# A change to a kernel

A Trainium2 kernel in raw Bass. Each change is traced through the code before it is run; then its result is given, and at the end why.

## The inputs

From the reference program:

~~~python
kernel_name = 'mk_perceiver_d2_seqx_r2_b8dc39'
~~~

The reference program's inputs, by name, type and shape:

~~~text
x: float32 [4, 128, 512]
ctx_1024: float32 [4, 2048, 512]
mask_1_bf0: bool [1]
L0_xattn_W1: float32 [512, 512]
L0_xattn_b1: float32 [512]
L0_xattn_W2: float32 [512, 512]
L0_xattn_b2: float32 [512]
L0_xattn_W3: float32 [512, 512]
L0_attn_beta: float32 [16]
L0_attn_Wq: float32 [512, 512]
L0_attn_bq: float32 [512]
L0_attn_Wk: float32 [512, 512]
L0_attn_bk: float32 [512]
L0_attn_Wv: float32 [512, 512]
L0_attn_bv: float32 [512]
L0_attn_Wo: float32 [512, 512]
L0_attn_bo: float32 [512]
L0_ffn_Wg: float32 [8, 512]
L0_ffn_W1: float32 [8, 1024, 512]
L0_ffn_W2: float32 [8, 1024, 512]
L0_ffn_W3: float32 [8, 512, 1024]
L1_xattn_Wq: float32 [512, 512]
L1_xattn_Wk: float32 [512, 512]
L1_xattn_Wv: float32 [512, 512]
L1_xattn_Wo: float32 [512, 512]
L1_attn_W_qkv: float32 [3072, 512]
L1_attn_b_qkv: float32 [3072]
L1_attn_W_o: float32 [512, 1024]
L1_attn_b_o: float32 [512]
L1_ffn_w1: float32 [2048, 512]
L1_ffn_b1: float32 [2048]
L1_ffn_w2: float32 [512, 2048]
L1_ffn_b2: float32 [512]
~~~

## The kernel

This version passes the check below. Parts that the changes do not touch are left out, as marked.

~~~python
from contextlib import ExitStack
import concourse.bass as bass
from concourse import mybir
from concourse.alu_op_type import AluOpType as ALU
ACT = mybir.ActivationFunctionType
AX = mybir.AxisListType.X
F32 = mybir.dt.float32
F32R = mybir.dt.float32r
BF16 = mybir.dt.bfloat16
P = 128
D = 512
KC = D // P
NB = 4
T = NB * P
# ... lines 15 to 20 left out
H0, DH0 = 16, 32
H1, DH1 = 16, 64
DQ = H1 * DH1
FF = 2048
FC = FF // P
KB = 256
# ... lines 27 to 30 left out
def build(nc, a, out, stages=LAST):
    ctx = ExitStack()
    with ctx:
        def sb(name, shape, dt=F32):
            return ctx.enter_context(nc.sbuf_tensor(name, shape, dt))
        def sem(name):
            return ctx.enter_context(nc.semaphore(name))
        X = sb("X", [P, NB, D])
        Y = sb("Y", [P, NB, D])
        XT = sb("XT", [P, KC, T])
        BI = sb("BI", [P, 8 * KB])
        FA = sb("FA", [P, 104 * KB])
        RA = sb("RA", [P, 64 * KB], F32R)
        ident = sb("ident", [P, P])
        identb = sb("identb", [P, P], BF16)
        caus = sb("caus", [P, P])
        ones = sb("ones", [P, P])
        rev8 = sb("rev8", [P, NE])
        st = sb("st", [P, NB, 6])
        mv = sb("mv", [P, NB, 2])
# ... lines 51 to 56 stand in the diff
        TB = (4, 5, 7, 4)
        def bank(i, n=1):
            return PS[:, 512 * i:512 * (i + n)]
        def fa(kb, n):
            return FA[:, kb * KB:(kb + n) * KB]
        def ra(kb, n):
            return RA[:, kb * KB:(kb + n) * KB]
        def v3(ap, n):
            return ap.rearrange("p (a n) -> p a n", a=n)
# ... lines 66 to 75 left out
        a_qp = v3(BI[:, :], KC)
        b_w = [v3(fa(8 * i, 8), KC) for i in range(4)]
        b_z = v3(fa(32, 16), 8)
# ... lines 79 to 84 stand in the diff
        c_wg = fa(30, 1)[:, 0:KC * NE].rearrange("p (k e) -> p k e", k=KC)
        c_xh, c_xl = v3(ra(0, 8), KC), v3(ra(8, 8), KC)
        c_wh = [v3(ra(16 + 12 * i, 6), 3) for i in range(2)]
# ... lines 88 to 96 left out
        d_pt = v3(BI[:, :], 16)
# ... lines 98 to 102 left out
        d_cl = [v3(ra(24 + 16 * i, 8), KC) for i in range(2)]
        d_rx = sb("d_rx", [P, D])
        g_ = sb("per_token", [P, 192])
        e_w = [v3(fa(16 * i, 16), KC) for i in range(3)]
        e_qt, e_kt = v3(fa(48, 16), 8), v3(fa(64, 16), 8)
        e_v = v3(fa(80, 16), NB)
        e_wo = v3(fa(0, 16), 8)
        e_e = v3(fa(16, 32), 64)
        e_zt = v3(fa(48, 16), 8)
        def e_head(g, j):
            return 8 * (g // 2) + 2 * j + g % 2
        def e_place(h):
            return 8 * (h // 8) + 4 * (h % 2) + h % 8 // 2
        e_nm, e_rs, e_ri = g_[:, 0:64], g_[:, 64:128], g_[:, 128:192]
        QC = 2048
        NQ = D * FF // P // QC
# ... lines 119 to 141 left out
        ln_done = sem("ln_done")
# ... lines 143 to 167 left out
        x_added = sem("x_added")
        bw_landed = [sem(f"b_w{i}_landed") for i in range(4)]
        bb_landed = sem("b_b_landed")
        b_p = sem("b_p")
        b_zq = sem("b_zq")
        b_beta = sem("b_beta")
        b_zs = sem("b_zs")
        b_u = sem("b_u")
# ... lines 176 to 181 stand in the diff
        c_diff = sem("c_diff")
        c_e = sem("c_e")
        c_xhd = sem("c_xh_done")
# ... lines 185 to 222 left out
        ew_landed = [sem(f"e_w{i}_landed") for i in range(4)]
        eb_landed = sem("e_b_landed")
        e_pj = sem("e_pj")
        e_eva = sem("e_eva")
        e_evd = sem("e_evd")
        e_s = sem("e_s")
        e_m = sem("e_m")
# ... lines 230 to 236 left out
        fb_landed = sem("f_b_landed")
# ... lines 238 to 259 left out
        def _(sp):
            sp.dma_start(X[:, :, :], a["x"].rearrange("b p d -> p b d")).then_inc(x_landed, 16)
# ... lines 262 to 276 left out
            if stages >= 2:
# ... lines 278 to 281 left out
                for i, name in enumerate(("l0a_bq", "l0a_bk", "l0a_bv", "l0a_bo")):
                    sp.dma_start(BI[:, D * i:D * (i + 1)], a[name].partition_broadcast(P)).then_inc(bb_landed, 16)
                sp.dma_start(sm[:, 64:80], a["beta"].partition_broadcast(P)).then_inc(bb_landed, 16)
            if stages >= 3:
                sp.wait_ge(b_p, 12)
# ... lines 287 to 290 left out
                with sp.Fori(1, NE * UE // NST) as q:
                    for j in range(NST):
                        sp.wait_ge(c_lo3, q * NST + (j - NST + 1))
                        sp.dma_start(c_st[j].unsqueeze(1), a["moe_w"][bass.ds(q * NST + j, 1)].rearrange(
                            "u p a n -> p u a n")).then_inc(c_landed[j], 16)
            if stages >= 4:
# ... lines 297 to 299 left out
                with sp.Fori(1, NB * NCH // 2) as q:
                    for j in range(2):
                        sp.wait_ge(d_lo, q * 2 + (j - 1))
                        sp.dma_start(d_st[j].unsqueeze(1), a["ctx_t"][bass.ds(q * 2 + j, 1)].rearrange(
                            "u p a n -> p u a n")).then_inc(d_landed[j], 16)
                sp.wait_ge(d_s, 4 * H0 * NB + AHEAD)
                sp.dma_start(d_wo, a["l1x_w"][3]).then_inc(dw_landed[3], 16)
            if stages >= 5:
                sp.wait_ge(d_lo, NB * NCH)
                sp.dma_start(e_w[0], a["l1a_w"][0]).then_inc(ew_landed[0], 16)
                sp.wait_ge(proj_done, 12)
                for i in range(1, 3):
                    sp.dma_start(e_w[i], a["l1a_w"][i]).then_inc(ew_landed[i], 16)
                sp.dma_start(BI[:, 0:DQ], a["l1a_bv"].partition_broadcast(P)).then_inc(eb_landed, 16)
                sp.dma_start(BI[:, DQ:DQ + D], a["l1a_bo"].partition_broadcast(P)).then_inc(eb_landed, 16)
                sp.wait_ge(e_pj, 8)
                sp.dma_start(e_wo, a["l1a_wo"]).then_inc(ew_landed[3], 16)
            if stages >= 6:
                sp.dma_start(f_b1, a["l1f_b1"].partition_broadcast(P)).then_inc(fb_landed, 16)
                sp.dma_start(d_rx[:, :], a["l1f_b2"].partition_broadcast(P)).then_inc(fb_landed, 16)
                sp.wait_ge(d_pj, 8 * NCH * NB)
                for i in range(2):
                    sp.dma_start(f_wb[i], wq[i]).then_inc(fw_landed[i], 16)
                for t in range(NB):
                    sp.wait_ge(x_added, 16 + t + 1)
                    sp.dma_start(out[t], X[:, t, :]).then_inc(out_stored, 16)
                sp.wait_ge(out_stored, 16 * NB)
                return
            sp.wait_ge(x_added, 4 * stages if stages < 3 else 4 * (stages - 1))
            if stages == 3:
                sp.wait_ge(c_acc, NE + AHEAD)
            sp.dma_start(out.rearrange("b p d -> p b d"), X[:, :, :]).then_inc(out_stored, 16)
            sp.wait_ge(out_stored, 16)
        @block.gpsimd
        def _(pool):
            pool.memset(ident[:, :], 0.0).then_inc(const_step, 1)
            pool.memset(caus[:, :], 0.0).then_inc(const_step, 1)
# ... lines 337 to 340 left out
            pool.affine_select(out=ident[:, :], in_=ident[:, :], compare_op=ALU.not_equal, fill=1.0, base=0,
                               pattern=[[-1, P]], channel_multiplier=1).then_inc(const_step, 1)
            pool.affine_select(out=caus[:, :], in_=caus[:, :], compare_op=ALU.is_ge, fill=NEG, base=0,
# ... lines 344 to 349 stand in the diff
                steps = [0]
                def q_link(ins):
                    steps[0] += 1
                    ins.then_inc(q_step, 1)
                    pool.wait_ge(q_step, steps[0])
                def q_load(k):
                    i, part = k // NQ, slice(QC * (k % NQ), QC * (k % NQ + 1))
# ... lines 357 to 361 left out
                for k in range(2 * NQ):
                    pool.wait_ge(q_landed[k % 3], 16 * (k // 3 + 1))
                    for f in range(2):
# ... lines 365 to 367 left out
                        q_link(pool.tensor_scalar(q_abs, w, 0.0, 2.0, ALU.max, ALU.mult))
                        q_link(pool.tensor_tensor(q_acc if first else q_abs, q_abs, w, ALU.subtract))
                        if not first:
                            q_link(pool.tensor_tensor(q_acc, q_acc, q_abs, ALU.add))
                    if k + 3 < 2 * NQ:
                        q_load(k + 3)
                    if k % NQ == NQ - 1:
                        n, i = half // 2, k // NQ
                        while n:
                            dst = q_acc[:, 0:n] if n > 1 else sm[:, 200 + i:201 + i]
                            q_link(pool.tensor_tensor(dst, q_acc[:, 0:n], q_acc[:, n:2 * n], ALU.add))
# ... lines 379 to 402 left out
            if stages >= 4:
# ... lines 404 to 409 left out
                with pool.Fori(0, NB) as b:
                    pool.wait_ge(d_s, b * (4 * H0) + AHEAD)
                    for j in range(4):
                        dst = d_qz.rearrange("p (g j) n -> p g j n", j=4)[32 * j:32 * j + 32, :, j, :]
                        pool.tensor_copy(dst, Y[32 * j:32 * j + 32, :, bass.ds(b * P, P)]).then_inc(d_qzd, 1)
        N_CONST = 1 + NE + 2
        @block.tensor
        def _(pe):
            for signal in (c_h, c_y, d_s):
                pe.sem_inc(signal, AHEAD)
            def turn_tokens(n):
                for t in range(NB):
                    pe.wait_ge(ln_done, NB * n + t + 1)
# ... lines 423 to 428 left out
            def gemm(dst, lhs, rhs, k):
                for i in range(k):
                    last = pe.matmul(dst, lhs(i), rhs(i), start=(i == 0), stop=(i == k - 1))
                return last
# ... lines 433 to 451 left out
            for oc in range(KC):
                gemm(bank(4 + oc), lambda i: a_wa[:, i, P * oc:P * (oc + 1)], lambda i: XT[:, i, :], KC).then_inc(a_q, 1)
            pe.wait_ge(a_qev, 4)
            pe.wait_ge(aw_landed[1], 16)
            for oc in range(KC):
                gemm(bank(oc), lambda i: a_wb[:, i, P * oc:P * (oc + 1)], lambda i: a_qt[:, i, :], KC).then_inc(a_qpd, 1)
# ... lines 458 to 463 left out
            def a_scores(b):
                for c in range(NCH):
# ... lines 466 to 468 left out
                    gemm(bank(c), lambda i: a_qp[:, i, P * b:P * (b + 1)], lambda i: a_ct[c][:, i, :], KC).then_inc(a_s, 1)
# ... lines 470 to 501 left out
            if stages >= 2:
                turn_tokens(1)
                wait_xt(1)
                for m in range(3):
                    pe.wait_ge(bw_landed[m], 16)
                    for t in range(NB):
                        n = 4 * m + t
                        if m == 1:
                            pe.wait_ge(x_added, t + 1)
                        if m == 2:
                            pe.wait_ge(b_zq, t + 1)
                        gemm(bank(n % 8), lambda i: XT[:, i, P * t:P * (t + 1)], lambda i: b_w[m][:, i, :], KC) \
                            .then_inc(b_p, 1)
# ... lines 515 to 520 left out
            if stages >= 3:
# ... lines 522 to 539 left out
                def c_out(u, j):
# ... lines 541 to 543 left out
                    for t in range(NB):
                        tk = slice(P * t, P * (t + 1))
# ... lines 546 to 561 left out
            if stages >= 4:
# ... lines 563 to 569 left out
                def d_project(b, first):
                    for c in range(NCH):
                        s = c % 2
                        pe.wait_ge(d_lo, b * NCH + (c + 1))
                        for j in range(4):
                            for m in range(2):
# ... lines 576 to 578 left out
                                elif n == 0:
                                    pe.wait_ge(d_exp, b * (4 * H0) + AHEAD)
# ... lines 581 to 590 left out
                def score(b, h, c):
                    if h:
                        pe.wait_ge(d_exp, b * (4 * H0) + (4 * (h - 1) + c + 1) + AHEAD)
                    pe.matmul(bank(c), d_qz[:, h, :], d_kt[:, h // 4, CH * c:CH * (c + 1)],
                              start=True, stop=True).then_inc(d_s, 1)
                def turn(b, h, g):
                    pe.wait_ge(d_exp, b * (4 * H0) + (4 * h + g + 1) + AHEAD)
                    if g == 3:
                        pe.wait_ge(d_pte, b * (2 * H0) + (2 * h + 1) + AHEAD)
                    else:
                        pe.wait_ge((d_pto, d_pto, d_pte)[g], b * (2 * H0) + 2 * h + AHEAD)
# ... lines 602 to 605 left out
                def mix(b, h, g):
                    r, q = 32 * (h % 4), P * (h // 4)
                    pe.wait_ge(d_pto if g % 2 else d_pte, b * (2 * H0) + (2 * h + g // 2 + 1) + AHEAD)
# ... lines 609 to 622 left out
                with pe.Fori(0, NB) as b:
# ... lines 624 to 627 left out
                    for h in range(H0):
# ... lines 629 to 636 left out
                    mix(b, H0 - 2, 3)
                    turn_and_mix(b, H0 - 1)
                    mix(b, H0 - 1, 3)
                    pe.wait_ge(d_rxd, b + 1)
                    for g in range(KC):
                        last = pe.transpose(bank(7)[:, P * g:P * (g + 1)], d_rx[:, P * g:P * (g + 1)], ident[:, :])
# ... lines 643 to 646 left out
            if stages >= 5:
                pe.wait_ge(x_added, 12)
                turn_tokens(4)
                wait_xt(4)
                for m in range(2):
                    pe.wait_ge(ew_landed[m], 16)
                    for oc in range(8):
                        n = 8 * m + oc
                        if m:
                            pe.wait_ge(e_evd if oc % 2 else e_eva, oc // 2 + 1)
# ... lines 657 to 683 stand in the diff
                        r = 64 * (h % 2)
                        last = pe.matmul(bank(h // 2)[r:r + 64, P * b:P * (b + 1)], e_v[:, b, DH1 * h:DH1 * (h + 1)],
                                         e_e[:, H1 * b + e_place(h), :], start=True, stop=True)
                last.then_inc(e_z, 1)
                pe.wait_ge(e_zev, 4)
                pe.wait_ge(e_zevd, 4)
                pe.wait_ge(ew_landed[3], 16)
                project_out(e_wo, 8, src=e_zt, first=4)
            if stages >= 6:
# ... lines 693 to 701 left out
                for t in range(NB):
                    if t >= 2:
                        pe.wait_ge(f_hd, t - 1)
                    for f in range(4):
                        last = gemm(bank(4 * (t % 2) + f), lambda i: f_yt[:, i, P * t:P * (t + 1)],
# ... lines 707 to 717 left out
                def f_down(t):
                    pe.wait_ge(f_hta, t + 1)
                    pe.wait_ge(f_htd, t + 1)
                    if t >= 2:
                        pe.wait_ge(x_added, 16 + t - 1)
# ... lines 723 to 730 left out
        def _(act):
# ... lines 732 to 736 left out
            def take_root(t=slice(0, NB)):
                roots[0] += 1
                act.wait_ge(root_asked, roots[0])
                act.activation(root[:, t], rstd[:, t], ACT.Sqrt).then_inc(root_done, 1)
            def xt_chunks(n):
                act.wait_ge(ln_turned, n + 1)
                for c in range(2):
                    copy(XT[:, c, :], bank(c)).then_inc(xt_act, 1)
            def out_chunks(n):
                act.wait_ge(o_turned, n + 1)
                for c in range(2):
                    copy(XT[:, c, :], bank(c)).then_inc(o_act, 1)
# ... lines 749 to 751 left out
            for oc in range(KC):
                act.wait_ge(a_q, oc + 1)
                act.activation(a_qt[:, oc, :], bank(4 + oc), ACT.Identity, bias=b1c[:, oc:oc + 1]).then_inc(a_qev, 1)
# ... lines 755 to 757 left out
            for b in range(NB):
# ... lines 759 to 761 left out
                for f in range(2):
                    act.activation(a_p[:, 1024 * f:1024 * (f + 1)], bank(2 * f, 2), ACT.Exp, bias=sm[:, 8 + b:9 + b],
# ... lines 764 to 768 left out
            if stages >= 2:
# ... lines 770 to 772 left out
                act.activation(sm[:, 80:96], sm[:, 64:80], ACT.Exp).then_inc(b_beta, 1)
                for m in range(2):
                    hf = slice(2048 * m, 2048 * (m + 1))
                    act.wait_ge(b_zs, m + 1)
# ... lines 777 to 784 stand in the diff
            if stages >= 3:
                take_root()
                xt_chunks(2)
                act.wait_ge(xt_act, 6)
                act.wait_ge(xt_dve, 6)
                copy(c_xh, XT[:, :, :]).then_inc(c_xhd, 1)
                act.wait_ge(c_diff, 1)
                act.activation(sm[:, 120:124], sm[:, 116:120], ACT.Exp).then_inc(c_e, 1)
# ... lines 793 to 812 left out
                if stages >= 4:
                    d_split_weights(1)
                c_expert(NE - 1, True)
            if stages >= 4:
# ... lines 817 to 830 left out
                for oc in range(KC):
                    act.wait_ge(d_q, oc + 1)
                    copy(Y[:, oc, :], bank(4 + oc)).then_inc(d_qev, 1)
                def d_batch(b, final):
# ... lines 835 to 843 left out
                    for h in range(H0):
                        if h:
                            evac(b, h - 1, 0)
                        act.wait_ge(d_nb, b * H0 + (h + 1))
                        if h >= 2:
                            act.wait_ge(d_t, b * (4 * H0) + 4 * (h - 1))
                        for c in range(NCH):
                            act.activation(d_p[h % 2][:, CH * c:CH * (c + 1)], bank(c), ACT.Exp,
                                           bias=sm[:, 128 + h % 2:129 + h % 2], scale=float(DH0) ** -0.5,
# ... lines 853 to 860 left out
                    evac(b, H0 - 1, 0)
                    evac(b, H0 - 1, 2)
                def evac(b, h, g):
                    act.wait_ge(d_t, b * (4 * H0) + (4 * h + g + 1))
# ... lines 865 to 868 left out
            if stages >= 5:
# ... lines 870 to 872 left out
                for m in range(2):
                    for oc in range(0, 8, 2):
                        n = 8 * m + oc
                        act.wait_ge(e_pj, n + 1)
                        act.activation((e_qt, e_kt)[m][:, oc, :], bank((4 + n) % 8), ACT.Identity,
                                       bias=(bqc, bkc)[m][:, oc:oc + 1]).then_inc(e_eva, 1)
                for i in range(64):
                    act.wait_ge(e_mx, i // 4 + 1)
                    act.activation(e_e[:, i, :], e_e[:, i, :], ACT.Exp, bias=e_nm[:, i:i + 1],
                                   accum_out=e_rs[:, i:i + 1]).then_inc(e_exp, 1)
                act.wait_ge(e_z, 1)
                for i in range(0, 8, 2):
                    copy(e_zt[:, i, :], bank(i)).then_inc(e_zev, 1)
            if stages >= 6:
                take_root()
# ... lines 888 to 895 left out
                def f_scale(t):
                    act.activation(f_h[t], f_h[t], ACT.Copy, scale=rstd[:, t:t + 1]).then_inc(f_hr, 1)
                def f_integer(t):
# ... lines 899 to 901 left out
                    act.activation(f_hb[t % 2], f_h[t], ACT.Copy, bias=-MAGIC).then_inc(f_hbd, 1)
# ... lines 903 to 917 left out
        def _(v):
# ... lines 919 to 921 left out
            def link(ins):
                count[0] += 1
                ins.then_inc(dve, 1)
                v.wait_ge(dve, count[0])
            roots = [0]
            def inverse_root(ins, t=slice(0, NB)):
                roots[0] += 1
                ins.then_inc(root_asked, 1)
                v.wait_ge(root_done, roots[0])
                x, y, z = rstd[:, t], root[:, t], rtmp[:, t]
                link(v.reciprocal(y, y))
                link(v.tensor_tensor(z, y, y, ALU.mult))
# ... lines 934 to 965 stand in the diff
                    v.tensor_copy(XT[:, c, :], bank(c)).then_inc(xt_dve, 1)
            def out_chunks(n):
                v.wait_ge(o_turned, n + 1)
                for c in range(2, 4):
                    v.tensor_copy(XT[:, c, :], bank(c)).then_inc(o_dve, 1)
            def add_projection(n, first=4):
# ... lines 972 to 980 stand in the diff
                v.tensor_copy(a_qp[:, oc, :], bank(oc)).then_inc(a_qpe_dve, 1)
            v.wait_ge(a_qb, 1)
            v.tensor_copy(sm[:, 0:4], bank(4)[:, 0:4]).then_inc(a_qpe_dve, 1)
            v.wait_ge(a_qpe_dve, 3)
            def a_take(b):
                link(v.tensor_tensor(sm[:, 24 + b:25 + b], sm[:, 16 + 2 * b:17 + 2 * b],
                                     sm[:, 17 + 2 * b:18 + 2 * b], ALU.add))
                link(v.reciprocal(sm[:, 28 + b:29 + b], sm[:, 24 + b:25 + b]))
                v.wait_ge(a_pv, 4 * (b + 1))
                v.tensor_scalar(a_ao[:, b, :], bank(4), sm[:, 28 + b:29 + b], None, ALU.mult).then_inc(a_o, 1)
            for b in range(NB):
# ... lines 992 to 995 left out
                link(v.tensor_scalar(sm[:, 40 + b:41 + b], sm[:, 32 + 2 * b:33 + 2 * b], sm[:, 33 + 2 * b:34 + 2 * b],
                                     sm[:, b:b + 1], ALU.max, ALU.add))
                v.tensor_scalar(sm[:, 8 + b:9 + b], sm[:, 40 + b:41 + b], sm[:, b:b + 1], -1.0 / 32,
                                ALU.subtract, ALU.mult).then_inc(a_nb, 1)
# ... lines 1000 to 1008 left out
            if stages >= 2:
                layernorm(1)
# ... lines 1011 to 1013 left out
                link(v.tensor_scalar(sm[:, 96:112], sm[:, 80:96], float(DH0) ** 0.5, None, ALU.mult))
                link(v.reciprocal(sm[:, 80:96], sm[:, 96:112]))
# ... lines 1016 to 1044 stand in the diff
                den = b_s2[:, 256:320].rearrange("p (s h) -> p s h", s=4)
# ... lines 1046 to 1054 stand in the diff
                    link(v.tensor_tensor(pr[:, 0:n, :].rearrange("p a (h d) -> p a h d", h=H0),
                                         att[:, s, 0:n, :].unsqueeze(3).broadcast_to([P, n, H0, DH0]),
                                         b_v[:, 0:n, :].rearrange("p a (h d) -> p a h d", h=H0), ALU.mult))
                    link(v.tensor_reduce(b_ao[:, s, :], pr[:, 0:n, :].rearrange("p t n -> p n t"), AX, ALU.add))
                    o3 = b_ao[:, s, :].rearrange("p (h d) -> p h d", h=H0)
                    v.tensor_tensor(o3, o3, rden[:, s, :].unsqueeze(2).broadcast_to([P, H0, DH0]), ALU.mult) \
# ... lines 1061 to 1063 left out
            if stages >= 3:
                layernorm(2)
# ... lines 1066 to 1069 left out
                v.tensor_tensor(c_xl, XT[:, :, :], c_xh.bitcast(F32), ALU.subtract).then_inc(c_xld, 1)
# ... lines 1071 to 1078 left out
                def over_e(ap):
                    return ap.unsqueeze(2).broadcast_to([P, NB, NE])
                rv = rev8[:, :].unsqueeze(1).broadcast_to([P, NB, NE])
                link(v.tensor_copy(gt, bank(7)[:, 0:NB * NE].rearrange("p (t e) -> p t e", t=NB)))
                src = gt
                for i in range(2):
                    link(v.tensor_reduce(m12[i], src, AX, ALU.max))
                    link(v.tensor_tensor(oh[i], src, over_e(m12[i]), ALU.is_equal))
                    link(v.tensor_tensor(oh[i], oh[i], rv, ALU.mult))
# ... lines 1088 to 1092 left out
                v.tensor_tensor(sm[:, 116:120], m12[1], m12[0], ALU.subtract).then_inc(c_diff, 1)
# ... lines 1094 to 1100 left out
                def c_low12(u, k):
                    v.wait_ge(c_hi12, u + 1)
                    v.tensor_tensor(c_wl[k % 2][:, 0:2, :], c_st[k % NST][:, 0:2, :],
                                    c_wh[k % 2][:, 0:2, :].bitcast(F32), ALU.subtract).then_inc(c_lo12, 1)
                def c_low3(u, k):
                    v.wait_ge(c_hi3, u + 1)
                    v.tensor_tensor(c_wl[k % 2][:, 2, :], c_st[k % NST][:, 2, :],
                                    c_wh[k % 2][:, 2, :].bitcast(F32), ALU.subtract).then_inc(c_lo3, 1)
                def c_unit(e, j, final=False):
# ... lines 1110 to 1115 left out
                    v.tensor_tensor(c_tt, c_sg, bank(2 * s), ALU.mult).then_inc(c_t, 1)
                    v.wait_ge(c_t, u + 1 + AHEAD)
                    v.tensor_tensor(c_g, c_tt, bank(2 * s + 1), ALU.mult).then_inc(c_gd, 1)
# ... lines 1119 to 1121 left out
                    v.tensor_tensor(c_gl[s], c_g, c_gh[s].bitcast(F32), ALU.subtract).then_inc(c_gld, 1)
                def c_accumulate(e):
                    v.wait_ge(c_y, e * UE + UE + AHEAD)
                    for t in range(NB):
                        last = v.scalar_tensor_tensor(X[:, t, :], bank(4 + t), wt[:, t, bass.ds(e, 1)], X[:, t, :],
                                                      ALU.mult, ALU.add)
                    last.then_inc(c_acc, 1)
                    v.wait_ge(c_acc, e + 1 + AHEAD)
                def d_low_weights(i):
                    v.wait_ge(d_whd, 2 - i)
                    v.tensor_tensor(d_wl[i], d_ws[i], d_wh[i].bitcast(F32), ALU.subtract).then_inc(d_wld, 1)
# ... lines 1133 to 1138 left out
                if stages >= 4:
                    d_low_weights(1)
                for j in range(1, UE):
                    c_unit(NE - 1, j, final=(j == UE - 1))
                c_accumulate(NE - 1)
            if stages >= 4:
# ... lines 1145 to 1151 stand in the diff
                d_low(1, 1)
                def evac(b, h, g):
                    v.wait_ge(d_t, b * (4 * H0) + (4 * h + g + 1))
                    v.tensor_copy(d_pt[:, 4 * g:4 * g + 4, :], v3(bank(TB[g]), 4)).then_inc(d_pto, 1)
                def d_batch(b, final):
# ... lines 1157 to 1163 left out
                    for h in range(H0):
                        for c in range(NCH):
                            v.wait_ge(d_s, b * (4 * H0) + (4 * h + c + 1) + AHEAD)
                            v.tensor_reduce(sm[:, 130 + c:131 + c], bank(c), AX, ALU.max).then_inc(d_mx, 1)
                        v.wait_ge(d_mx, b * (5 * H0) + (5 * h + 4))
                        v.tensor_reduce(sm[:, 134:135], sm[:, 130:134], AX, ALU.max).then_inc(d_mx, 1)
                        v.wait_ge(d_mx, b * (5 * H0) + (5 * h + 5))
                        v.tensor_scalar(sm[:, 128 + h % 2:129 + h % 2], sm[:, 134:135],
                                        -float(DH0) ** -0.5, None, ALU.mult).then_inc(d_nb, 1)
# ... lines 1173 to 1177 left out
                    evac(b, H0 - 1, 1)
                    evac(b, H0 - 1, 3)
                    v.wait_ge(d_exp, b * (4 * H0) + 4 * H0 + AHEAD)
                    rs = sm[:, 136:200].rearrange("p (h c) -> p h c", c=NCH)
                    v.tensor_reduce(sm[:, 64:80], rs, AX, ALU.add).then_inc(d_sum, 1)
# ... lines 1183 to 1185 left out
                    v.tensor_copy(d_rx[:, :].rearrange("p (h d) -> p h d", h=H0),
                                  sm[:, 80:96].unsqueeze(2).broadcast_to([P, H0, DH0])).then_inc(d_rxd, 1)
                    v.wait_ge(d_rt, b + 1)
                    v.tensor_copy(d_rx[:, :], bank(7)).then_inc(d_sum, 1)
                    v.wait_ge(d_sum, b * 3 + 3)
                    v.wait_ge(d_pv, b * H0 + H0)
                    v.tensor_tensor(XT[:, :, bass.ds(b * P, P)], v3(bank(6), KC), v3(d_rx[:, :], KC), ALU.mult) \
# ... lines 1193 to 1197 left out
            if stages >= 5:
                layernorm(4, rms=1.1920929e-07)
                xt_chunks(4)
                v.wait_ge(eb_landed, 32)
                for t in range(NB):
                    last = v.tensor_tensor(X[:, t, :], X[:, t, :], BI[:, DQ:DQ + D], ALU.add)
                link(last)
                for m in range(2):
                    for oc in range(1, 8, 2):
                        n = 8 * m + oc
# ... lines 1208 to 1217 stand in the diff
                    link(v.reciprocal(e_ri[:, 16 * b:16 * (b + 1)], e_rs[:, 16 * b:16 * (b + 1)]))
                    for f in range(2):
                        v4 = e_v[:, b, D * f:D * (f + 1)].rearrange("p (j q d) -> p j q d", j=4, q=2)
# ... lines 1221 to 1233 stand in the diff
                v.wait_ge(e_z, 1)
                for i in range(1, 8, 2):
                    v.tensor_copy(e_zt[:, i, :], bank(i)).then_inc(e_zevd, 1)
                add_projection(3)
            if stages >= 6:
                layernorm(5, rms=1e-5)
                v.wait_ge(ln_done, 24)
                link(v.tensor_reduce(sm[:, 212:216], Y[:, :, :], AX, ALU.max, apply_absolute_value=True))
                def int8_scale(m, dq, dqs, n):
                    link(v.tensor_scalar(m, m, 1e-5, None, ALU.max))
                    link(v.reciprocal(dq, m))
                    v.tensor_scalar(dqs, m, 1.0 / 127.0, wmean[:, n:n + 1], ALU.mult, ALU.mult)
                    link(v.tensor_scalar(dq, dq, 127.0, None, ALU.mult))
                int8_scale(sm[:, 212:216], sm[:, 220:224], sm[:, 224:228], 0)
                for t in range(NB):
                    last = v.tensor_scalar(Y[:, t, :], Y[:, t, :], sm[:, 220 + t:221 + t], 127.0, ALU.mult, ALU.min)
# ... lines 1250 to 1263 stand in the diff
                                           ALU.mult, ALU.add).then_inc(f_hd, 1)
                def f_max(t):
                    v.wait_ge(f_gel, t + 1)
# ... lines 1267 to 1273 left out
                inverse_root(v.tensor_scalar(rstd[:, :], sm[:, 216:220], 1.0 / FF, 1e-5, ALU.mult, ALU.add))
                link(v.tensor_tensor(sm[:, 232:236], sm[:, 232:236], rstd[:, :], ALU.mult))
                v.sem_inc(f_ready, 1)
                int8_scale(sm[:, 232:236], sm[:, 244:248], sm[:, 248:252], 1)
                def f_round(t):
                    v.wait_ge(f_hr, t + 1)
                    link(v.tensor_scalar(f_h[t], f_h[t], sm[:, 244 + t:245 + t], 127.0, ALU.mult, ALU.min))
                    v.tensor_scalar(f_h[t], f_h[t], -128.0, MAGIC, ALU.max, ALU.add).then_inc(f_hc, 1)
# ... lines 1282 to 1286 left out
                def f_add(t):
                    v.wait_ge(f_m2, t + 1)
                    v.scalar_tensor_tensor(X[:, t, :], bank(4 * (t % 2) + 2), sm[:, 248 + t:249 + t], X[:, t, :],
                                           ALU.mult, ALU.add).then_inc(x_added, 1)
# ... lines 1291 to 1341 left out
~~~

## The check

Each version is built for the chip and then run in the instruction-level simulator with its race detector on. The run must end, and the outputs must be finite and agree with the reference within bounds. A version can fail by a data race, a semaphore race, a deadlock, NaN or inf, wrong values, a read of memory that it has not written, or a refusal by the build. The simulator fills memory that was never written with NaN and refuses most reads of bytes that still belong to an earlier tile. The race detector takes semaphore waits and drains, with what follows from them, as order. Queue order serves between TensorE's matmuls and transposes, except in the row-tile case below; on another engine it does not order a compute instruction's write after an earlier compute instruction's read, whatever the distance. It also counts as data races, when nothing orders them, two engines on one PSUM bank and 32-partition quadrant, reads included; two matmuls from different row tiles of one tiling mode into one bank and quadrant; and two Pool instructions in which different Q7 cores both read or both write the same 16 partitions, the cores being counted from each operand's start partition. A wait on an engine's compute instruction covers its earlier compute instructions. Most reads of SBUF or PSUM bytes last written under another tensor's name are refused, padding included.

## Change 1, to the kernel above

~~~diff
--- before.py
+++ after.py
@@ -51,6 +51,7 @@
         rstd = sb("rstd", [P, NB])
         root = sb("root", [P, NB])
         rtmp = sb("rtmp", [P, NB])
+        first_root = sb("first_root", [P, NB])
         sm = sb("sm", [P, 256])
         bcol = sb("bcol", [P, 32])
         PS = ctx.enter_context(nc.psum_tensor("PS", [P, 8 * 512], F32))
@@ -79,6 +80,7 @@
         b_v = v3(fa(48, 8), NB)
         b_s1, b_s2, b_s3 = fa(56, 16), fa(72, 16), fa(88, 16)
         b_ao = v3(fa(88, 8), NB)
+        b_qks = [v3(fa(96, 6), 3), v3(fa(64, 8), 4)]
         NST = 4
         c_st = [v3(fa(6 * i, 6), 3) for i in range(NST)]
         c_sg, c_tt, c_g = fa(24, 2), fa(26, 2), fa(28, 2)
@@ -176,6 +178,8 @@
         b_w1p = sem("b_w1p")
         b_ln = sem("b_ln")
         b_o = sem("b_o")
+        b_sp = sem("b_sp")
+        b_qk = sem("b_qk")
         cg_landed = sem("c_wg_landed")
         c_landed = [sem(f"c_w{i}_landed") for i in range(NST)]
         c_gate = sem("c_gate")
@@ -344,6 +348,12 @@
                                pattern=[[1, P]], channel_multiplier=-1).then_inc(const_ready, 1)
             pool.wait_ge(const_step, 3)
             pool.tensor_copy(identb[:, :], ident[:, :]).then_inc(const_ready, 1)
+            if stages >= 2:
+                pool.wait_ge(b_sp, 2)
+                for s in range(2, NB):
+                    n = s + 1
+                    pool.tensor_tensor(b_qks[s - 2], b_z[:, s:s + 1, :].broadcast_to([P, n, D]), b_z[:, 4:4 + n, :],
+                                       ALU.mult).then_inc(b_qk, 1)
             if stages >= 4:
                 pool.wait_ge(proj_done, 8)
             if stages >= 6:
@@ -657,27 +667,32 @@
                         gemm(bank((4 + n) % 8), lambda i: e_w[m][:, i, P * oc:P * (oc + 1)],
                              lambda i: XT[:, i, :], KC).then_inc(e_pj, 1)
                 pe.wait_ge(ew_landed[2], 16)
-                for t in range(NB):
-                    for f in range(2):
-                        n = 2 * t + f
-                        pe.wait_ge(e_evd if n % 2 else e_eva, 4 + n // 2 + 1)
-                        gemm(bank((4 + n) % 8), lambda i: XT[:, i, P * t:P * (t + 1)],
-                             lambda i: e_w[2][:, i, D * f:D * (f + 1)], KC).then_inc(e_pj, 1)
+                def e_values(n):
+                    t, f = n // 2, n % 2
+                    if n < 2:
+                        pe.wait_ge(e_evd if n else e_eva, 7)
+                    elif n >= 4:
+                        pe.wait_ge(e_evd, 8 + n - 3)
+                    gemm(bank(n % 4), lambda i: XT[:, i, P * t:P * (t + 1)],
+                         lambda i: e_w[2][:, i, D * f:D * (f + 1)], KC).then_inc(e_pj, 1)
+                e_values(0)
+                e_values(1)
                 pe.wait_ge(e_eva, 8)
                 pe.wait_ge(e_evd, 8)
                 for g in range(16):
-                    if g < 8:
-                        pe.wait_ge(e_evd, 8 + g + 1)
-                    else:
-                        pe.wait_ge(e_m, g - 8 + 1)
+                    if g >= 4:
+                        pe.wait_ge(e_m, g - 3)
                     for j in range(4):
                         b, h = g // 4, e_head(g % 4, j)
                         r = slice(64 * (h % 2), 64 * (h % 2) + 64)
                         tk = slice(P * b, P * (b + 1))
-                        last = pe.matmul(bank((4 + g) % 8)[:, P * j:P * (j + 1)], e_kt[r, h // 2, tk],
+                        last = pe.matmul(bank(4 + g % 4)[:, P * j:P * (j + 1)], e_kt[r, h // 2, tk],
                                          e_qt[r, h // 2, tk], start=True, stop=True)
                     last.then_inc(e_s, 1)
+                    if g % 2 and g < 12:
+                        e_values(2 + g // 2)
                 pe.wait_ge(e_m, 16)
+                pe.wait_ge(e_evd, 16)
                 for b in range(NB):
                     pe.wait_ge(e_vs, b + 1)
                     for h in range(H1):
@@ -777,8 +792,6 @@
                     act.activation(b_s1[:, hf], fa(32 + 8 * m, 8), ACT.Abs).then_inc(b_u, 1)
                     act.wait_ge(b_u, 2 * m + 1)
                     act.activation(b_s1[:, hf], b_s1[:, hf], ACT.Exp, scale=-1.0).then_inc(b_u, 1)
-                for m in range(2):
-                    hf = slice(2048 * m, 2048 * (m + 1))
                     act.wait_ge(b_w1p, m + 1)
                     act.activation(b_s3[:, hf], b_s2[:, hf], ACT.Ln).then_inc(b_ln, 1)
                 out_chunks(1)
@@ -934,32 +947,23 @@
                 link(v.tensor_tensor(z, z, x, ALU.mult))
                 link(v.tensor_scalar(z, z, -0.5, 1.5, ALU.mult, ALU.add))
                 link(v.tensor_tensor(x, y, z, ALU.mult))
-            def layernorm(n, rms=None):
-                for t in range(NB):
-                    last = v.bn_stats(st[:, t, :], X[:, t, :])
-                link(last)
-                for t in range(NB):
-                    last = v.bn_aggr(mv[:, t, :], st[:, t, :])
-                link(last)
+            def statistics(t):
+                link(v.bn_stats(st[:, t, :], X[:, t, :]))
+                link(v.bn_aggr(mv[:, t, :], st[:, t, :]))
+            def layernorm(n, rms=None, known=True):
+                if not known:
+                    for t in range(NB):
+                        statistics(t)
                 inverse_root(v.tensor_scalar(rstd[:, :], mv[:, :, 1], 1e-5, None, ALU.add))
-                for t in range(NB):
-                    last = v.tensor_scalar(Y[:, t, :], X[:, t, :], mv[:, t, 0:1], rstd[:, t:t + 1],
-                                           ALU.subtract, ALU.mult)
-                    if rms is None:
-                        last.then_inc(ln_done, 1)
-                if rms is None:
-                    return
-                link(last)
-                for t in range(NB):
-                    last = v.bn_stats(st[:, t, :], Y[:, t, :])
-                link(last)
-                for t in range(NB):
-                    last = v.bn_aggr(mv[:, t, :], st[:, t, :])
-                link(last)
-                link(v.tensor_tensor(rstd[:, :], mv[:, :, 0], mv[:, :, 0], ALU.mult))
-                inverse_root(v.scalar_tensor_tensor(rstd[:, :], rstd[:, :], rms, mv[:, :, 1], ALU.add, ALU.add))
-                for t in range(NB):
-                    v.tensor_scalar(Y[:, t, :], Y[:, t, :], rstd[:, t:t + 1], None, ALU.mult).then_inc(ln_done, 1)
+                if rms is not None:
+                    v.tensor_copy(first_root[:, :], rstd[:, :])
+                    link(v.tensor_tensor(rtmp[:, :], rstd[:, :], mv[:, :, 1], ALU.mult))
+                    link(v.tensor_tensor(rstd[:, :], rtmp[:, :], rstd[:, :], ALU.mult))
+                    inverse_root(v.tensor_scalar(rstd[:, :], rstd[:, :], rms, None, ALU.add))
+                    link(v.tensor_tensor(rstd[:, :], rstd[:, :], first_root[:, :], ALU.mult))
+                for t in range(NB):
+                    v.tensor_scalar(Y[:, t, :], X[:, t, :], mv[:, t, 0:1], rstd[:, t:t + 1],
+                                    ALU.subtract, ALU.mult).then_inc(ln_done, 1)
             def xt_chunks(n):
                 v.wait_ge(ln_turned, n + 1)
                 for c in range(2, 4):
@@ -972,9 +976,10 @@
                 for t in range(NB):
                     v.wait_ge(proj_done, NB * n + t + 1)
                     v.tensor_tensor(X[:, t, :], X[:, t, :], bank(first + t), ALU.add).then_inc(x_added, 1)
-                v.wait_ge(x_added, NB * (n + 1))
+                    v.wait_ge(x_added, NB * n + t + 1)
+                    statistics(t)
             v.wait_ge(x_landed, 16)
-            layernorm(0)
+            layernorm(0, known=False)
             xt_chunks(0)
             for oc in range(2, 4):
                 v.wait_ge(a_qpd, oc + 1)
@@ -1016,29 +1021,47 @@
                 for t in range(NB):
                     last = v.tensor_tensor(X[:, t, :], X[:, t, :], BI[:, 3 * D:4 * D], ALU.add)
                 link(last)
-                for m in range(2):
-                    for t in range(NB):
-                        n = 4 * m + t
-                        v.wait_ge(b_p, n + 1)
-                        v.tensor_tensor(b_z[:, n, :], bank(n), BI[:, D * m:D * (m + 1)], ALU.add).then_inc(b_zq, 1)
+                def b_add(m, t):
+                    n = 4 * m + t
+                    v.wait_ge(b_p, n + 1)
+                    v.tensor_tensor(b_z[:, n, :], bank(n), BI[:, D * m:D * (m + 1)], ALU.add).then_inc(b_zq, 1)
+                def b_scale(m):
                     v.wait_ge(b_zq, 4 * (m + 1))
                     z4 = b_z[:, 4 * m:4 * m + 4, :].rearrange("p a (h d) -> p a h d", h=H0)
                     sc = sm[:, 80:96].unsqueeze(1).unsqueeze(3).broadcast_to([P, 4, H0, DH0])
                     v.tensor_tensor(z4, z4, sc, ALU.mult).then_inc(b_zs, 1)
-                for t in range(NB):
+                def b_add_v(t):
                     v.wait_ge(b_p, 8 + t + 1)
                     v.tensor_tensor(b_v[:, t, :], bank(t), BI[:, 2 * D:3 * D], ALU.add).then_inc(b_zq, 1)
-                for m in range(2):
+                def b_one_more(m):
                     hf = slice(2048 * m, 2048 * (m + 1))
                     v.wait_ge(b_u, 2 * m + 2)
                     v.tensor_scalar(b_s2[:, hf], b_s1[:, hf], 1.0, None, ALU.add).then_inc(b_w1p, 1)
-                for m in range(2):
+                    v.wait_ge(b_w1p, m + 1)
+                    link(v.scalar_tensor_tensor(b_s1[:, hf], b_s2[:, hf], -1.0, b_s1[:, hf], ALU.add, ALU.subtract))
+                def b_softplus(m):
                     hf = slice(2048 * m, 2048 * (m + 1))
                     v.wait_ge(b_ln, m + 1)
-                    link(v.scalar_tensor_tensor(b_s2[:, hf], b_s2[:, hf], -1.0, b_s1[:, hf], ALU.add, ALU.subtract))
-                    link(v.tensor_tensor(b_s3[:, hf], b_s3[:, hf], b_s2[:, hf], ALU.subtract))
+                    link(v.tensor_tensor(b_s3[:, hf], b_s3[:, hf], b_s1[:, hf], ALU.subtract))
                     zf = fa(32 + 8 * m, 8)
-                    link(v.scalar_tensor_tensor(zf, zf, 0.0, b_s3[:, hf], ALU.max, ALU.add))
+                    v.scalar_tensor_tensor(zf, zf, 0.0, b_s3[:, hf], ALU.max, ALU.add).then_inc(b_sp, 1)
+                for t in range(NB):
+                    b_add(0, t)
+                b_scale(0)
+                b_add(1, 0)
+                b_add(1, 1)
+                b_one_more(0)
+                b_add(1, 2)
+                b_add(1, 3)
+                b_scale(1)
+                b_softplus(0)
+                b_add_v(0)
+                b_one_more(1)
+                b_add_v(1)
+                b_add_v(2)
+                b_softplus(1)
+                b_add_v(3)
+                v.wait_ge(b_sp, 2)
                 v.wait_ge(b_zq, 12)
                 pr = v3(b_s1[:, 0:2048], 4)
                 att = b_s2[:, 0:256].rearrange("p (s t h) -> p s t h", s=4, t=4)
@@ -1046,9 +1069,14 @@
                 rden = b_s2[:, 320:384].rearrange("p (s h) -> p s h", s=4)
                 for s in range(NB):
                     n = s + 1
-                    link(v.tensor_tensor(pr[:, 0:n, :], b_z[:, s:s + 1, :].broadcast_to([P, n, D]), b_z[:, 4:4 + n, :],
-                                         ALU.mult))
-                    link(v.tensor_reduce(att[:, s, 0:n, :], pr[:, 0:n, :].rearrange("p a (h d) -> p a h d", h=H0),
+                    qk = pr[:, 0:n, :]
+                    if s < 2:
+                        link(v.tensor_tensor(qk, b_z[:, s:s + 1, :].broadcast_to([P, n, D]), b_z[:, 4:4 + n, :],
+                                             ALU.mult))
+                    else:
+                        v.wait_ge(b_qk, s - 1)
+                        qk = b_qks[s - 2]
+                    link(v.tensor_reduce(att[:, s, 0:n, :], qk.rearrange("p a (h d) -> p a h d", h=H0),
                                          AX, ALU.add))
                     link(v.tensor_reduce(den[:, s, :], att[:, s, 0:n, :].rearrange("p t h -> p h t"), AX, ALU.add))
                     link(v.reciprocal(rden[:, s, :], den[:, s, :]))
@@ -1145,7 +1173,7 @@
                 def d_low(n, s):
                     v.wait_ge(d_hi, n + 1)
                     v.tensor_tensor(d_cl[s], d_st[s], d_ch[s].bitcast(F32), ALU.subtract).then_inc(d_lo, 1)
-                layernorm(3)
+                layernorm(3, known=False)
                 d_low_weights(0)
                 d_low(0, 0)
                 xt_chunks(3)
@@ -1208,10 +1236,10 @@
                         v.wait_ge(e_pj, n + 1)
                         v.tensor_scalar((e_qt, e_kt)[m][:, oc, :], bank((4 + n) % 8),
                                         (bqc, bkc)[m][:, oc:oc + 1], None, ALU.add).then_inc(e_evd, 1)
-                for n in range(8):
+                def e_add_v(n):
                     v.wait_ge(e_pj, 16 + n + 1)
                     f = n % 2
-                    v.tensor_tensor(e_v[:, n // 2, D * f:D * (f + 1)], bank((4 + n) % 8), BI[:, D * f:D * (f + 1)],
+                    v.tensor_tensor(e_v[:, n // 2, D * f:D * (f + 1)], bank(n % 4), BI[:, D * f:D * (f + 1)],
                                     ALU.add).then_inc(e_evd, 1)
                 def e_scale(b):
                     v.wait_ge(e_exp, 16 * (b + 1))
@@ -1221,13 +1249,17 @@
                         ri = e_ri[:, 16 * b + 8 * f:16 * b + 8 * f + 8].rearrange("p (q j) -> p j q", q=2)
                         last = v.tensor_tensor(v4, v4, ri.unsqueeze(3).broadcast_to([P, 4, 2, DH1]), ALU.mult)
                     last.then_inc(e_vs, 1)
+                e_add_v(0)
+                e_add_v(1)
                 for g in range(16):
                     v.wait_ge(e_s, g + 1)
                     eg = e_e[:, 4 * g:4 * g + 4, :]
-                    v.tensor_tensor(eg, v3(bank((4 + g) % 8), 4), caus[:, :].unsqueeze(1).broadcast_to([P, 4, P]),
+                    v.tensor_tensor(eg, v3(bank(4 + g % 4), 4), caus[:, :].unsqueeze(1).broadcast_to([P, 4, P]),
                                     ALU.add).then_inc(e_m, 1)
                     v.wait_ge(e_m, g + 1)
                     v.tensor_reduce(e_nm[:, 4 * g:4 * g + 4], eg, AX, ALU.max, negate=True).then_inc(e_mx, 1)
+                    if g % 2 and g < 12:
+                        e_add_v(2 + g // 2)
                     if g % 4 == 1 and g > 4:
                         e_scale(g // 4 - 1)
                 e_scale(3)
@@ -1250,14 +1282,14 @@
                 link(last)
                 link(v.tensor_scalar(Y[:, :, :], Y[:, :, :], -128.0, MAGIC, ALU.max, ALU.add))
                 v.tensor_scalar(f_yb, Y[:, :, :], MAGIC, None, ALU.subtract).then_inc(f_ybd, 1)
-                v.wait_ge(fb_landed, 32)
-                for t in range(NB):
-                    last = v.tensor_tensor(X[:, t, :], X[:, t, :], d_rx[:, :], ALU.add)
-                link(last)
                 v.wait_ge(f_yt_t, 1)
                 for i in range(2):
                     last = v.tensor_copy(f_yt[:, 2 * i:2 * i + 2, :], v3(bank(4 + i).bitcast(BF16), 2))
                 last.then_inc(f_ytd, 1)
+                v.wait_ge(fb_landed, 32)
+                for t in range(NB):
+                    last = v.tensor_tensor(X[:, t, :], X[:, t, :], d_rx[:, :], ALU.add)
+                link(last)
                 def f_take(t):
                     v.wait_ge(f_m1, t + 1)
                     v.scalar_tensor_tensor(f_h[t], bank(4 * (t % 2), 4), sm[:, 224 + t:225 + t], f_b1,
~~~

### Trace

1. Hunks in order.
- `first_root`: a new [P,4] SBUF tensor.
- `b_qks`: fa(96,6) and fa(64,8) inside FA. New semaphores `b_sp` and `b_qk`.
- Pool: waits `b_sp` 2, then makes two products into `b_qks`, each incrementing `b_qk`.
- PE stage 5: V projections become `e_values(n)` on banks n%4, scores go to banks 4+g%4, and the two are interleaved. One wait on `e_evd` 16 is added.
- ACT stage 2: the Abs/Exp and Ln loops are merged.
- DVE `layernorm`: `statistics(t)` moves into `add_projection`; the rms path is computed from the variance.
- DVE stage 2: reordered; `b_s1` holds the correction; `b_sp` increments; products for s=2,3 come from Pool.
- `layernorm(3, known=False)`.
- DVE stage 5: `e_add_v(n)` on banks n%4, interleaved with the scores.
- Stage 6: the `d_rx` addition moves after the `f_yt` copies.

2. Space and bytes of `b_qks`. The only new space is 16 bytes per partition. fa(96,6) is 1536 columns, 3x512, the tail of `b_s3`; fa(64,8) is 2048 columns, 4x512, the second half of `b_s1`. `pr` is fa(56,8) and `b_ao` is fa(88,8), so both are disjoint from it. Does Pool overwrite bytes still being read? The last reader of `b_s3` second half is the `scalar_tensor_tensor` that increments `b_sp`, and the reader of `b_s1` before it is linked. `pool.wait_ge(b_sp, 2)` covers both. Pool's operands are all SBUF and start at partition 0, so the Q7 cores match. DVE reads the products after `b_qk` 1 and 2. Closed.

3. Stage 2 waits. ACT m=0: `b_zs` 1, Abs gives `b_u` 1, Exp gives `b_u` 2, waits `b_w1p` 1, Ln gives `b_ln` 1; then m=1 needs `b_zs` 2. DVE: `b_add(0,*)`, `b_scale(0)` (`b_zs` 1), two adds, `b_one_more(0)` (`b_u` 2, `b_w1p` 1), two adds, `b_scale(1)` (`b_zs` 2), `b_softplus(0)` (`b_ln` 1). Is there a cycle at m=1? `b_one_more(1)` needs `b_u` 4, which follows `b_zs` 2, already given; `b_softplus(1)` needs `b_ln` 2, which follows `b_w1p` 2. PE's m=2 waits `b_zq` 1..4, given by the first adds, and `b_zq` still counts 1..12 in order. No cycle. The rewrite of `b_s1` comes after `v.wait_ge(b_w1p, m + 1)`, and ACT's Exp on that half is covered by `b_u`. Same arithmetic: (w-1)-u.

4. Layernorm. `statistics` follows `v.wait_ge(x_added, NB * n + t + 1)`, so X[t] has landed, and its two instructions are linked. X changes after that only following the next layernorm in the printed lines; the experts' sums before layernorm 3 are met by `known=False`. The code before the next layernorm is partly left out, and nothing is assumed of it. In the rms path `tensor_copy` to `first_root` is unlinked, but the next instruction's link covers it, as a wait covers earlier instructions. The value is r1/sqrt(var*r1^2 + rms), the old result up to the nearly zero mean. The final Y instruction now reads X unlinked while stage 5 adds a bias to X: is the write ordered? `xt_chunks(4)` waits `ln_turned` 5, which PE reaches only after `ln_done` 20. Stage 6 has `v.wait_ge(ln_done, 24)`. Closed.

5. Stage 5 banks. Q/K n=12 left bank 0 to ACT, oc=4, `e_eva` 7; n=13 left bank 1 to DVE, `e_evd` 7. `e_values(0)` and `(1)` wait exactly these. Banks 2 and 3 follow `e_eva` 8 and `e_evd` 8. `e_values(4)` on bank 0 waits `e_evd` 9, which is `e_add_v(0)`; `e_values(7)` waits 12, `e_add_v(3)`. Score g=4 on bank 4 waits `e_m` 1, g=15 waits `e_m` 12. The final mixing waits `e_m` 16 and `e_evd` 16. Banks are sound, and `e_pj` runs 17..24 in the same order on both sides.

6. Stage 5 progress. DVE after g=1 waits `e_pj` 19, which PE posts after score 1; after g=11 it waits 24, posted after score 11. PE's `e_values(7)` needs `e_add_v(3)`, which DVE does after g=3. `e_scale(1)` at g=9 needs V blocks 2 and 3, done after g=1 and 3, and the linked reciprocal orders them. `e_scale(3)` needs blocks 6 and 7, done after 9 and 11. No deadlock.

7. Stage 5 SBUF lifetimes, since weights are now read during the scores. `e_w = [v3(fa(16 * i, 16), KC) ...]` puts `e_w[2]` at fa 32..47. `e_e = v3(fa(16, 32), 64)` is fa 16..47. Score group g writes `e_e[:, 4 * g:4 * g + 4, :]`, 512 columns, fa(16+2g, 2). g=0 writes 16..17, part of `e_w[1]`, whose reads ended before the scores. g=7 writes 30..31. g=8 writes 32..33, which is `e_w[2][:, 0, 0:512]`. Has PE finished with it? `e_values(6)` (f=0) reads `e_w[2][:, i, 0:512]`, thus these bytes at i=0, and it is issued after score 9, when `g % 2 and g < 12` holds for g=9.

8. Is that pair ordered? DVE's g=8 write waits `e_s` 9, posted by score 8, before `e_values(6)`. So the write is not behind the read. Is the read behind the write? PE before `e_values(6)` has waited `e_m` 6 (score 9 waits g-3) and `e_evd` 11 (`e_add_v(2)`, after g=1). `e_m` 9 would be needed; score 12 is the first to wait for it. Nothing orders them. Likewise g=9 writes fa 34..35, `e_w[2][:, 0, 512:1024]`, while `e_values(7)` after score 11 reads it having waited only `e_m` 8. `e_values(5)` and earlier are safe: score 8's `e_s` 9 comes after them, and the Trainium skill has matmuls complete in program order. The old code finished all eight V projections before any score.

9. Stage 6: moving the X addition past the `f_yt` copies keeps its `fb_landed` wait and link, and no X reader stands between. Closed.

10. Weighing. The decisive fault is DVE's masked scores of group 8 overwriting V weights that PE has yet to read, with no wait either way; it exists on every schedule. The same overlap could also give wrong V values for token block 3, but the detector should report the unordered accesses first. A data race on FA in stage 5 is forecast.

Verdict before the run: it fails with a data race (chance of passing: 4 in 100).

### Result

The version failed with a data race.

~~~text
RaceCondition: Single-core race (core 0)
WRITE(FA) without proper synchronization with prior op READ(FA) which is PE instruction #6769, but this WRITE is only synchronized with PE instructions through #6764.
Prior Instruction I-3511 :  PE Matmult wait:S[e_evd]>=11 out=[dt.float32@PS_set+1024:[[4096, 128], [1, 512]]] in=[dt.float32@FA_set+8192:[[26624, 128], [1, 512]], dt.float32@XT_set+384:[[2048, 128], [1, 128]]] start_tensor_calc=True stop_tensor_calc=False tile_size=(128, 128) tile_position=(0, 0) 
Current Instruction I-6639 : DVE TensorTensor wait:S[e_s]>=9 out=[dt.float32@FA_set+8192:[[26624, 128], [1, 512]]] in=[dt.float32@PS_set+2048:[[4096, 128], [1, 512]], dt.float32@caus_set:[[128, 128], [0, 4], [1, 128]]] op=AluOpType.add  update:S[e_m]++1
~~~

## Trying a fix

Steps 7 and 8 found this: the write at `FA_set+8192` is group 8's `e_e` store after `e_s` 9, and the read with `e_evd` 11 is `e_values(6)`. A repair must issue `e_values(2)` to `e_values(7)` before score 8, with DVE's evacuations matched.

~~~diff
--- before.py
+++ after.py
@@ -690,6 +690,6 @@
                                          e_qt[r, h // 2, tk], start=True, stop=True)
                     last.then_inc(e_s, 1)
-                    if g % 2 and g < 12:
-                        e_values(2 + g // 2)
+                    if 2 <= g < 8:
+                        e_values(g)
                 pe.wait_ge(e_m, 16)
                 pe.wait_ge(e_evd, 16)
@@ -1259,6 +1259,6 @@
                     v.wait_ge(e_m, g + 1)
                     v.tensor_reduce(e_nm[:, 4 * g:4 * g + 4], eg, AX, ALU.max, negate=True).then_inc(e_mx, 1)
-                    if g % 2 and g < 12:
-                        e_add_v(2 + g // 2)
+                    if 2 <= g < 8:
+                        e_add_v(g)
                     if g % 4 == 1 and g > 4:
                         e_scale(g // 4 - 1)
~~~

`e_values(7)` now precedes score 8, so `e_s` 9 puts every read of `e_w[2]` before DVE's first write there. `e_values(6)` and `e_values(7)` need `e_evd` 11 and 12, given after DVE's groups 2 and 3, so no cycle arises. `e_pj` still ends at 24, and `e_scale(b)` finds its blocks ready. What remains is a later fault in stage 6 or in the shortened rms arithmetic, which the race may have hidden. Chance of passing: 88 in 100.

The patched version passed the check.

The simulator run confirms order for stage 5 and passes what follows; the patched version was not run on a chip. The patch cures the fault, giving up the placing of the last two V projections after scores 9 and 11. "A repair must issue" them "before score 8" is too strong: a DVE wait on `e_pj` 24 ahead of group 8's write would also order it, since score 11 needs only `e_m` 8.

## Why change 1 failed

The check's rule decides it: a write after another engine's read needs a wait that covers that read. Before the change all eight V projections preceded every score, so `e_s` 1 already covered their reads. The Trainium skill's overview calls unsynchronised concurrent access to one memory a real hazard, so a chip could compute token block 3's V from overwritten weights (not run).

The trace in hindsight. Steps 7 and 8 decided it. Step 2 has one slip: `b_qks[0]` is called "the tail of `b_s3`", but `b_s3` is fa 88..103 and fa(96,6) is 96..101, so 102..103 remain. Step 8's second pair, g=9 against `e_values(7)`, is real by the code. A third is unlisted: g=11 writes fa 38..39, `e_w[2][:, 1, 512:1024]`, waiting `e_s` 12, posted before `e_values(7)`. The patched version orders all of these. Its pass settles the doubts on `b_sp`, `b_qk`, `first_root`, the statistics and the banks for the simulator only. Step 4 notes left-out lines before the next layernorm.

To carry over. When a change interleaves a stage's matmuls with the next stage, recompute in columns which buffers shared their memory on the strength of the old order, and check that every overwriting write is ordered after the moved reads, by a wait or by what follows from waits.
